# A change to a kernel

A Trainium2 kernel in Tile for eight cores. Each change is traced through the code before it is run; then its result is given, and at the end why.

## The inputs

From the reference program:

~~~python
kernel_name = 'mk_adj_resnorm_d2_adj_r2_282e44'
~~~

The reference program's inputs, by name, type and shape, before any split over the cores:

~~~text
x: bfloat16 [8, 1024, 128]
adj: bfloat16 [1024, 1024]
L0_gnn_W1: bfloat16 [128, 256]
L0_gnn_W2: bfloat16 [256, 512]
L0_gnn_W3: bfloat16 [512, 128]
L1_gnn_Wg0: bfloat16 [128, 128]
L1_gnn_bg0: bfloat16 [128]
L1_gnn_Wg1: bfloat16 [128, 128]
L1_gnn_bg1: bfloat16 [128]
L1_gnn_Wih: bfloat16 [4, 512, 128]
L1_gnn_Whh: bfloat16 [4, 512, 128]
L1_gnn_bih: bfloat16 [4, 512]
L1_gnn_bhh: bfloat16 [4, 512]
~~~

## The kernel

This version passes the check below.

~~~python
from contextlib import ExitStack
import concourse.bass as bass
import concourse.tile as tile
from concourse import mybir
from concourse.replica_groups import get_cc_xor_peer_info
ENG = mybir.EngineType
BF = mybir.dt.bfloat16
F32 = mybir.dt.float32
ACT = mybir.ActivationFunctionType
ALU = mybir.AluOpType
PSUM = bass.MemoryType.PSUM
P = 128
EPS = 1e-5
STREAMS = ((0, 384), (384, 768), (768, 1024))
GATES = (1, 0, 3, 2)
def input_shard_spec():
    return {"x": (("core_a", "core_b", "hbm"), None, None)}
def kernel(tc, ins, outs):
    nc = tc.nc
    out = outs[0]
    x, adj = ins["x"], ins["adj"]
    with (
        tc.tile_pool(name="const", bufs=1) as const,
        tc.tile_pool(name="work", bufs=2) as work,
        tc.tile_pool(name="cell", bufs=4) as cell,
    ):
        ones = const.tile([P, 512], BF, name="ones")
        nc.vector.memset(ones[:], 1.0)
        xs = const.tile([P, 8, P], BF, name="xs")
        for hf in range(2):
            nc.scalar.dma_start(
                out=xs[:, hf * 4:hf * 4 + 4, :], in_=x[0, hf * 512:hf * 512 + 512].rearrange("(t p) f -> p t f", p=P)
            )
        w1 = const.tile([P, 256], BF, name="w1")
        nc.scalar.dma_start(out=w1[:], in_=ins["L0_gnn_W1"][:, :])
        at = const.tile([P, 8, 1024], BF, name="at")
        wt = const.tile([P, 8, 1024], BF, name="wt")
        for nt in range(8):
            nc.sync.dma_start_transpose(
                out=at[:, :, nt * P:(nt + 1) * P], in_=adj[nt * P:(nt + 1) * P, :]
            )
        w2 = const.tile([P, 2, 512], BF, name="w2")
        nc.sync.dma_start(out=w2[:], in_=ins["L0_gnn_W2"].rearrange("(k p) h -> p k h", p=P))
        w3 = const.tile([P, 4, P], BF, name="w3")
        nc.sync.dma_start(out=w3[:], in_=ins["L0_gnn_W3"].rearrange("(k p) h -> p k h", p=P))
        wg = []
        for l in range(2):
            t = const.tile([P, P], BF, name=f"wg{l}")
            nc.sync.dma_start(out=t[:], in_=ins[f"L1_gnn_Wg{l}"][:, :])
            wg.append(t)
        bg0 = const.tile([P, P], BF, name="bg0")
        nc.sync.dma_start(out=bg0[:], in_=ins["L1_gnn_bg0"].rearrange("(o h) -> o h", o=1).to_broadcast([P, P]))
        bg1 = const.tile([P, P], BF, name="bg1")
        nc.gpsimd.memset(bg1[:], 0.0)
        nc.sync.dma_start(out=bg1[0:1, :], in_=ins["L1_gnn_bg1"].rearrange("(o h) -> o h", o=1))
        bg1_all = const.tile([P, P], BF, name="bg1_all")
        nc.sync.dma_start(out=bg1_all[:], in_=ins["L1_gnn_bg1"].rearrange("(o h) -> o h", o=1).to_broadcast([P, P]))
        wihT = const.tile([P, 1, 2048], BF, name="wihT")
        whhT = const.tile([P, 1, 1536], BF, name="whhT")
        nc.sync.dma_start_transpose(out=wihT[:], in_=ins["L1_gnn_Wih"].rearrange("s g h -> (s g) h"))
        nc.sync.dma_start_transpose(out=whhT[:], in_=ins["L1_gnn_Whh"][1:4].rearrange("s g h -> (s g) h"))
        bias = const.tile([P, 2048], BF, name="bias")
        nc.gpsimd.memset(bias[:], 0.0)
        nc.sync.dma_start(out=bias[0:1, :], in_=ins["L1_gnn_bih"].rearrange("(o s) g -> o (s g)", o=1))
        nc.sync.dma_start(out=bias[1:2, :], in_=ins["L1_gnn_bhh"].rearrange("(o s) g -> o (s g)", o=1))
        mhalf = const.tile([P, 8], F32, name="mhalf")
        nc.vector.memset(mhalf[:], -0.5)
        frac = const.tile([P, 1], BF, name="frac")
        nc.vector.memset(frac[:], 1.0 / P)
        ident = const.tile([P, P], BF, name="ident")
        nc.gpsimd.memset(ident[:], 1.0)
        nc.gpsimd.affine_select(
            out=ident[:], in_=ident[:], pattern=[[-1, P]], base=0, channel_multiplier=1,
            compare_op=ALU.is_equal, fill=0.0,
        )
        warm = work.tile([P, 1], BF, name="warm")
        nc.scalar.activation(warm[:], ones[:, 0:1], ACT.Sigmoid)
        mine = [const.tile([P, 2, P], BF, name=f"mine{i}") for i in range(4)]
        every = [const.tile([P, 8, 2, P], BF, name=f"every{i}") for i in range(4)]
        def centered(t, k, name):
            s = work.tile([P, k], F32, name="s" + name)
            for i in range(0, k, 2):
                nc.vector.tensor_reduce(
                    out=s[:, i:i + 2], in_=t[:, i:i + 2, :], axis=mybir.AxisListType.X, op=ALU.add, negate=True
                )
            nc.vector.tensor_scalar_mul(out=s[:], in0=s[:], scalar1=1.0 / P)
            c = const.tile([P, k, P], BF, name="c" + name)
            nc.gpsimd.tensor_tensor(
                out=c[:], in0=t[:], in1=s[:].rearrange("p (k o) -> p k o", o=1).to_broadcast([P, k, P]), op=ALU.add
            )
            return c
        yb = const.tile([P, 1024], BF, name="yb")
        sq = const.tile([P, 1024], BF, name="sq")
        u0 = const.tile([P, 8, P], BF, name="u0")
        rstd = const.tile([P, 8], F32, name="rstd")
        toss = const.tile([P, 2], F32, name="toss")
        h0T = const.tile([P, 1024], BF, name="h0T")
        u1 = const.tile([P, 8, P], BF, name="u1")
        x1T = const.tile([P, 1024], BF, name="x1T")
        epst = const.tile([P, 1], F32, name="epst")
        nc.vector.memset(epst[:], EPS)
        cmat = const.tile([P, P], BF, name="cmat")
        nc.gpsimd.tensor_scalar(out=cmat[:], in0=ident[:], scalar1=1.0 / P, scalar2=None, op0=ALU.subtract)
        H = const.tile([P, 1024], BF, name="H")
        last = const.tile([P, 256], BF, name="last")
        psum = ExitStack()
        banks = psum.enter_context(tc.tile_pool(name="banks", bufs=8, space=PSUM))
        if True:
            free = [banks.tile([P, 512], F32, name="bank") for _ in range(8)]
            a2p = [[free.pop(0) for nh in range(2)] for c in range(2)]
            def mm():
                free.append(free.pop(0))
                return free[-1]
            def take():
                return free.pop(0)
            ps = mm()
            for i in range(8):
                nc.tensor.matmul(ps[:], lhsT=ones[:, :P], rhs=ones[:], start=True, stop=True)
            h1 = const.tile([P, 8, 256], BF, name="h1")
            def layer2(i):
                for nh in range(i // 4 + 1):
                    hi = min(i + 1, nh * 4 + 4)
                    for c in range(2):
                        nc.tensor.matmul(
                            a2p[c][nh][:, :hi * P - nh * 512], lhsT=h1[:, i, c * P:(c + 1) * P],
                            rhs=wt[:, i, nh * 512:hi * P], start=i == nh * 4, stop=i == 7, skip_group_check=True,
                        )
                    if nh == i // 4:
                        for mt in range(i):
                            for c in range(2):
                                nc.tensor.matmul(
                                    a2p[c][nh][:, i * P - nh * 512:(i + 1) * P - nh * 512],
                                    lhsT=h1[:, mt, c * P:(c + 1) * P], rhs=wt[:, mt, i * P:(i + 1) * P],
                                    start=False, stop=False, skip_group_check=True,
                                )
            manual = ExitStack()
            manual.enter_context(tc.manual_schedule(engines={ENG.PE, ENG.Activation, ENG.DVE, ENG.Pool, ENG.SP}))
            a1s = [None] * 8
            def layer1(nt):
                ns = slice(nt * P, (nt + 1) * P)
                nc.vector.tensor_tensor(out=wt[:, :, ns], in0=at[:, :, ns], in1=at[:, :, ns], op=ALU.mult)
                ps = mm()
                for mt in range(8):
                    nc.tensor.matmul(ps[:, :P], lhsT=xs[:, mt, :], rhs=wt[:, mt, ns], start=mt == 0, stop=mt == 7)
                a1s[nt] = work.tile([P, P], BF, name="a1")
                nc.scalar.activation(a1s[nt][:], ps[:, :P], ACT.Copy)
            def expand1(nt):
                ps = mm()
                nc.tensor.matmul(ps[:, :256], lhsT=a1s[nt][:], rhs=w1[:], start=True, stop=True)
                nc.scalar.activation(h1[:, nt, :], ps[:, :256], ACT.Relu)
            for nt in range(8):
                layer1(nt)
                if nt:
                    expand1(nt - 1)
                if nt > 1:
                    layer2(nt - 2)
            expand1(7)
            layer2(6)
            layer2(7)
            xc = centered(xs, 8, "x")
            w3c = centered(w3, 4, "w")
            s3 = const.tile([P, 8, P], BF, name="s3")
            a2 = const.tile([P, 2, 1024], BF, name="a2")
            h2 = const.tile([P, 4, 1024], BF, name="h2")
            def evac_relu(eng, out, ps):
                if eng:
                    nc.vector.tensor_scalar_max(out=out, in0=ps, scalar1=0.0)
                else:
                    nc.scalar.activation(out, ps, ACT.Relu)
            def evac(eng, out, ps):
                if eng:
                    nc.vector.tensor_copy(out=out, in_=ps)
                else:
                    nc.scalar.activation(out, ps, ACT.Copy)
            def hidden(nh, hcs):
                ns = slice(nh * 512, nh * 512 + 512)
                for hc in hcs:
                    ps = mm()
                    for k in range(2):
                        nc.tensor.matmul(ps[:], lhsT=w2[:, k, hc * P:(hc + 1) * P], rhs=a2[:, k, ns], start=k == 0, stop=k == 1)
                    evac_relu(hc % 2, h2[:, hc, ns], ps[:])
            def support(nh):
                ps = mm()
                for q in range(4):
                    nt = nh * 4 + q
                    for k in range(4):
                        nc.tensor.matmul(
                            ps[:, q * P:(q + 1) * P], lhsT=h2[:, k, nt * P:(nt + 1) * P], rhs=w3c[:, k, :],
                            start=k == 0, stop=k == 3,
                        )
                evac(1 - nh, s3[:, nh * 4:nh * 4 + 4, :], ps[:].rearrange("p (a b) -> p a b", a=4))
            def aggregate(pt, lhs, w, lo, hi, mts, start=False):
                for mt in mts:
                    nc.tensor.matmul(
                        pt, lhsT=lhs[:, mt, :], rhs=w[:, mt, lo:hi], start=start and mt == 0, stop=mt == 7,
                        skip_group_check=True,
                    )
            for nh in range(2):
                for c in range(2):
                    evac(c, a2[:, c, nh * 512:nh * 512 + 512], a2p[c][nh][:])
            free += [t for pair in a2p for t in pair]
            hidden(0, range(4))
            hidden(1, range(4))
            support(0)
            support(1)
            nc.scalar.activation(toss[:, 0:1], s3[:, 4, 0:1], ACT.Sqrt, bias=epst[:], scale=0.0)
        yp = [None] * 4
        def third(nh, m0):
            for g in range(2):
                q = nh * 2 + g
                if m0 == 0:
                    yp[q] = mm()[:, :256]
                    for i in range(2):
                        nc.tensor.matmul(
                            yp[q][:, i * P:i * P + P], lhsT=xc[:, q * 2 + i, :], rhs=ident[:], start=i == 0, stop=False,
                            skip_group_check=True,
                        )
                aggregate(yp[q], s3, wt, q * 256, q * 256 + 256, range(m0, m0 + 4))
        def squares(q):
            nc.scalar.activation(sq[:, q * 256:q * 256 + 256], yp[q], ACT.Square)
        def plain(eng, q):
            evac(eng, yb[:, q * 256:q * 256 + 256], yp[q])
        def scale(nh):
            ts = slice(nh * 4, nh * 4 + 4)
            vp = mm()
            for q in range(4):
                lo = nh * 512 + q * P
                nc.tensor.matmul(vp[:, q:q + 1], lhsT=sq[:, lo:lo + P], rhs=frac[:], start=True, stop=True)
            nc.scalar.activation(rstd[:, ts], vp[:, :4], ACT.Sqrt, bias=epst[:])
            nc.vector.reciprocal(out=rstd[:, ts], in_=rstd[:, ts])
        def first_weights(nh):
            ps = mm()
            for q in range(4):
                lo = nh * 512 + q * P
                nc.tensor.matmul(ps[:, q * P:(q + 1) * P], lhsT=yb[:, lo:lo + P], rhs=wg[0][:], start=True, stop=True)
            for q in range(4):
                nt = nh * 4 + q
                nc.vector.scalar_tensor_tensor(
                    out=u0[:, nt, :], in0=ps[:, q * P:(q + 1) * P], scalar=rstd[:, nt:nt + 1], in1=bg0[:],
                    op0=ALU.mult, op1=ALU.add,
                )
        row = nc.dram_tensor("rstd_row", [1024], F32)
        rstd_all = const.tile([P, 1024], F32, name="rstd_all")
        def residual():
            nc.sync.dma_start(out=row[:].rearrange("(t p) -> p t", p=P), in_=rstd[:])
            nc.sync.dma_start(out=rstd_all[:], in_=row[:].rearrange("(o n) -> o n", o=1).to_broadcast([P, 1024]))
            nc.gpsimd.tensor_tensor(out=x1T[:], in0=yb[:], in1=rstd_all[:], op=ALU.mult)
        third(0, 0)
        third(0, 4)
        squares(0)
        plain(1, 1)
        squares(1)
        plain(1, 0)
        third(1, 0)
        scale(0)
        first_weights(0)
        third(1, 4)
        squares(2)
        squares(3)
        plain(0, 2)
        plain(1, 3)
        hp = [None] * 4
        def first(nh, m0, m1):
            for mt in range(m0, m1):
                for g in range(2):
                    q = nh * 2 + g
                    if mt == 0:
                        hp[q] = mm()[:, :256]
                    aggregate(hp[q], u0, at, q * 256, q * 256 + 256, (mt,), start=True)
        up = [None] * 4
        def second_bias(q):
            up[q] = mm()
            for i in range(2):
                nc.tensor.matmul(
                    up[q][:, i * P:i * P + P], lhsT=ones[:, :P], rhs=bg1[:], start=i == 0, stop=False,
                    skip_group_check=True,
                )
        def rectify(nh):
            for g in range(2):
                q = nh * 2 + g
                evac_relu(g, h0T[:, q * 256:q * 256 + 256], hp[q])
        def second_weights(nh):
            for g in range(2):
                q = nh * 2 + g
                plus = up[q] is None
                if plus:
                    up[q] = mm()
                for i in range(2):
                    nt = q * 2 + i
                    nc.tensor.matmul(
                        up[q][:, i * P:i * P + P], lhsT=h0T[:, nt * P:(nt + 1) * P], rhs=wg[1][:],
                        start=plus and i == 0, stop=True, skip_group_check=True,
                    )
                out, ps = u1[:, q * 2:q * 2 + 2, :], up[q][:, :256].rearrange("p (a b) -> p a b", a=2)
                if plus:
                    nc.vector.tensor_tensor(
                        out=out, in0=ps, in1=bg1_all[:].rearrange("p (o h) -> p o h", o=1).to_broadcast([P, 2, P]), op=ALU.add
                    )
                else:
                    evac(0, out, ps)
        first(0, 0, 4)
        scale(1)
        first_weights(1)
        residual()
        nc.scalar.activation(toss[:, 1:2], rstd[:, 4:5], ACT.Sigmoid)
        first(1, 0, 4)
        first(0, 4, 8)
        rectify(0)
        second_bias(1)
        first(1, 4, 7)
        second_weights(0)
        first(1, 7, 8)
        rectify(1)
        sp = [None] * 3
        def second(i, m0):
            lo, hi = STREAMS[i]
            if m0 == 0:
                sp[i] = take() if i == 2 else mm()
            aggregate(sp[i][:, :hi - lo], u1, at, lo, hi, range(m0, m0 + 4), start=m0 == 0)
        def settle(i, eng):
            lo, hi = STREAMS[i]
            evac_relu(eng, H[:, lo:hi], sp[i][:, :hi - lo])
        second(0, 0)
        second_weights(1)
        second(1, 0)
        slots = [(1, 0, q * 256, 256, {}) for q in range(4)]
        for p in (2, 3, 4):
            parts = STREAMS if p > 2 else [(q * 256, q * 256 + 256) for q in range(4)]
            states = [{} for _ in parts]
            slots += [(p, t, lo // p, hi // p - lo // p, st) for t in range(p) for (lo, hi), st in zip(parts, states)]
        last_slot = len(slots) - 1
        gate = [None] * len(slots)
        held = [None] * len(slots)
        tmp = [{} for _ in slots]
        def columns(i):
            p, t, w0, nw, _ = slots[i]
            return H[:, p * w0 + t:p * w0 + t + p * (nw - 1) + 1:p]
        def biases(i, first=True):
            p, t, w0, nw, _ = slots[i]
            if p == 1:
                held[i] = pair = [take() for _ in range(2)]
                view = pair[0].rearrange("p (a b) -> p a b", a=2)
                gate[i] = ([None, view[:, 0, :], view[:, 1, :], pair[1][:, :256]], view)
            else:
                held[i] = [take()]
                view = held[i][0].rearrange("p (a b) -> p a b", a=4)[:, :, :nw]
                gate[i] = ([view[:, s, :] for s in range(4)], view[:, 0 if t else 1:3, :])
            if first:
                for s in (0, 1, 2, 3)[t == 0:]:
                    bias_of(i, s)
        def bias_of(i, s):
            p, t, w0, nw, _ = slots[i]
            col = (p - 1) * 512 + GATES[s] * P
            nc.tensor.matmul(
                gate[i][0][s], lhsT=bias[:, col:col + P], rhs=ones[:, :nw], start=s == (t == 0) or (p == 1 and s == 3),
                stop=False, skip_group_check=True,
            )
        def inputs(i):
            p, t, w0, nw, _ = slots[i]
            late = held[i] is None
            if late:
                biases(i, False)
            for s in (0, 1, 2, 3)[t == 0:]:
                if late:
                    bias_of(i, s)
                col = (p - 1) * 512 + GATES[s] * P
                nc.tensor.matmul(
                    gate[i][0][s], lhsT=wihT[:, 0, col:col + P], rhs=columns(i), start=False, stop=t == 0,
                    skip_group_check=True,
                )
        def carried(i):
            p, t, w0, nw, st = slots[i]
            if t:
                for s in range(4):
                    col = (p - 2) * 512 + GATES[s] * P
                    nc.tensor.matmul(
                        gate[i][0][s], lhsT=whhT[:, 0, col:col + P], rhs=st["h"], start=False, stop=True,
                        skip_group_check=True,
                    )
        def gates(i):
            p, t, w0, nw, _ = slots[i]
            sg = tmp[i]["sg"] = cell.tile([P, 3, 256], BF, name="sg")
            gg = tmp[i]["gg"] = cell.tile([P, 256], BF, name="gg")
            nc.scalar.activation(sg[:, 0 if t else 1:3, :nw], gate[i][1], ACT.Sigmoid)
            nc.scalar.activation(gg[:, :nw], gate[i][0][3], ACT.Tanh)
            free.extend(held[i])
        def products(i):
            p, t, w0, nw, st = slots[i]
            sg, gg = tmp[i]["sg"], tmp[i]["gg"]
            c = tmp[i]["c"] = cell.tile([P, 256], BF, name="c")
            if t:
                fc = tmp[i]["fc"] = cell.tile([P, 256], BF, name="fc")
                ig = tmp[i]["ig"] = cell.tile([P, 256], BF, name="ig")
                nc.vector.tensor_tensor(out=fc[:, :nw], in0=sg[:, 0, :nw], in1=st["c"], op=ALU.mult)
                nc.vector.tensor_tensor(out=ig[:, :nw], in0=sg[:, 1, :nw], in1=gg[:, :nw], op=ALU.mult)
            else:
                nc.vector.tensor_tensor(out=c[:, :nw], in0=sg[:, 1, :nw], in1=gg[:, :nw], op=ALU.mult)
            st["c"] = c[:, :nw]
        def total(i):
            p, t, w0, nw, st = slots[i]
            if t:
                fc, ig = tmp[i]["fc"], tmp[i]["ig"]
                nc.vector.tensor_tensor(out=tmp[i]["c"][:, :nw], in0=fc[:, :nw], in1=ig[:, :nw], op=ALU.add)
        def squash(i):
            nw = slots[i][3]
            tmp[i]["tc"] = cell.tile([P, 256], BF, name="tc_")
            nc.scalar.activation(tmp[i]["tc"][:, :nw], tmp[i]["c"][:, :nw], ACT.Tanh)
        def output(i):
            p, t, w0, nw, st = slots[i]
            if t < p - 1:
                h = cell.tile([P, 256], BF, name="h")
                st["h"] = dst = h[:, :nw]
            else:
                dst = last[:, w0:w0 + nw] if p == 4 else columns(i)
            nc.vector.tensor_tensor(out=dst, in0=tmp[i]["sg"][:, 2, :nw], in1=tmp[i]["tc"][:, :nw], op=ALU.mult)
        zs, fin, mvs = [None] * 3, [None] * 5, [None] * 5
        def group(t, g):
            v = t[:].rearrange("p (a j q) -> p a q j", a=2, q=4)
            return v[:, :, 2, :] if g == 2 else v[:, g, 0:2, :]
        def quads(t, half):
            return t[:, half * 512:half * 512 + 512].rearrange("p (j q) -> p q j", q=4)
        def add_first(g):
            zs[g] = z = cell.tile([P, 2, 2, P], BF, name="z")
            nc.gpsimd.tensor_tensor(out=z[:, 0], in0=group(H, g), in1=group(x1T, g), op=ALU.add)
        def square_first(g):
            z = zs[g]
            nc.gpsimd.tensor_tensor(out=z[:, 1], in0=z[:, 0], in1=z[:, 0], op=ALU.mult)
        def rows_first(g):
            z = zs[g]
            ps = fin[g] = take().rearrange("p (a b) -> p a b", a=4)
            for r in range(2):
                nc.tensor.matmul(ps[:, r, :], lhsT=z[:, 0, r, :], rhs=cmat[:], start=True, stop=True)
            for r in range(2):
                for i in range(2):
                    nc.tensor.matmul(ps[:, 3, i * 4 + r:i * 4 + r + 1], lhsT=z[:, i, r, :], rhs=frac[:], start=True, stop=True)
        def variance_first(g):
            mv = mvs[g] = cell.tile([P, 4], F32, name="mv")
            ps = fin[g]
            nc.vector.tensor_copy(out=mv[:, :2], in_=ps[:, 3, 0:2])
            yield
            nc.vector.tensor_tensor(out=mv[:, :2], in0=mv[:, :2], in1=ps[:, 3, 0:2], op=ALU.mult)
            yield
            nc.vector.scalar_tensor_tensor(
                out=mv[:, :2], in0=ps[:, 3, 4:6], scalar=EPS, in1=mv[:, :2], op0=ALU.add, op1=ALU.subtract
            )
            yield
        def power(i, k):
            nc.gpsimd.tensor_tensor(out=mvs[i][:, :k], in0=mvs[i][:, :k], in1=mhalf[:, :k], op=ALU.pow)
        def scale_first(g):
            nc.vector.tensor_tensor(
                out=mine[g][:], in0=fin[g][:, 0:2, :],
                in1=mvs[g][:, :2].rearrange("p (a o) -> p a o", o=1).to_broadcast([P, 2, P]), op=ALU.mult,
            )
        def scale_third(half):
            nc.vector.tensor_scalar_mul(out=mine[2 + half][:, 0, :], in0=fin[2][:, half, :], scalar1=mvs[2][:, half:half + 1])
        def rows_last(half):
            ps = fin[3 + half] = take().rearrange("p (a b) -> p a b", a=4)
            nc.tensor.matmul(ps[:, 0, :], lhsT=quads(x1T, half)[:, 3, :], rhs=cmat[:], start=True, stop=False)
            nc.tensor.matmul(ps[:, 0, :], lhsT=last[:, half * P:half * P + P], rhs=cmat[:], start=False, stop=True)
        def variance_last(half):
            mvs[3 + half] = mv = cell.tile([P, 4], F32, name="mv")
            st = cell.tile([P, 6], F32, name="st")
            ag = cell.tile([P, 2], F32, name="ag")
            nc.vector.bn_stats(out=st[:], in_=fin[3 + half][:, 0, :])
            yield
            nc.vector.bn_aggr(out=ag[:], in_=st[:])
            yield
            if half:
                nc.scalar.activation(mv[:, 0:1], ag[:, 1:2], ACT.Sqrt, bias=epst[:])
                nc.vector.reciprocal(out=mv[:, 0:1], in_=mv[:, 0:1])
            else:
                nc.vector.tensor_scalar_add(out=mv[:, 0:1], in0=ag[:, 1:2], scalar1=EPS)
            yield
        def scale_last(half):
            nc.vector.tensor_scalar_mul(out=mine[2 + half][:, 1, :], in0=fin[3 + half][:, 0, :], scalar1=mvs[3 + half][:, 0:1])
        def gather(i):
            def dst(rk, half):
                t = out[rk].rearrange("r (h j q) f -> h j r q f", h=2, q=4)
                return t[half, :, :, 2:4] if i > 1 else t[half, :, :, 0:2]
            own, rest = mine[i], every[i]
            half = i % 2
            for j in {0: [0], 1: [1], 2: [2, 3], 3: []}[i]:
                nc.sync.dma_start(out=dst(slice(0, 1), j % 2)[:, 0], in_=mine[j][:])
            for arm in tc.SwitchCoreId([ENG.Pool, ENG.SP]):
                rk = arm.logical % 8
                if rk == 0:
                    if i == 0:
                        cc.wait_entry_barrier(synchronizes=[t[:] for t in every])
                    cc.wait_inc(cc.sems[i], 80, acquire=[rest[:, 1:8]])
                    nc.sync.dma_start(out=dst(slice(1, 8), half), in_=rest[:, 1:8])
                else:
                    peer = get_cc_xor_peer_info(arm.logical, rk, node_id_4=arm.node_id_4)
                    cc.remote_dma(
                        rest[:, rk], own[:], remote_sem=cc.sems[i], pid=peer.peer_pid,
                        routing_id=peer.peer_routing_id, dma_engine_mask=peer.peer_dma_mask,
                    )
        second(0, 4)
        settle(0, 1)
        second(1, 4)
        settle(1, 0)
        inputs(0)
        inputs(1)
        inputs(2)
        second(2, 0)
        second(2, 4)
        v = [variance_first(g) for g in range(3)]
        w = [variance_last(0), variance_last(1)]
        final = ExitStack()
        order = [0, 1, 2, 4, 3, 5, 6, 8, 7] + list(range(9, len(slots)))
        early = {10: [12, 13, 14], 11: [15], 12: [16, 17], 19: [21, 22, 23], 20: [24], 21: [25, 26]}
        behind = {1: [4], 2: [3], 4: [5], 3: [6, 8], 5: [9], 6: [7], 8: [10], 7: [11],
                  10: [12], 11: [13], 12: [14], 13: [15], 14: [16, 17], 15: [18], 16: [19], 17: [20],
                  19: [21], 20: [22], 21: [23], 22: [24], 23: [25, 26], 24: [27], 25: [28], 26: [29], 27: [30], 28: [31],
                  29: [32]}
        ready = set()
        def carry(i):
            if i not in ready:
                ready.add(i)
                carried(i)
        for n, i in enumerate(order):
            carry(i)
            gates(i)
            products(i)
            vs = {24: v[0], 25: v[1], 30: v[2]}.get(i)
            if i:
                squash(order[n - 1])
                if vs:
                    next(vs)
                output(order[n - 1])
                if vs:
                    next(vs)
            total(i)
            if i == 1:
                settle(2, 1)
                free.extend(sp[2:])
            if vs:
                next(vs)
            if i in (26, 27):
                scale_first(i - 26)
            if i in behind:
                carry(order[n + 1])
            for j in early.get(i, ()):
                biases(j)
            for j in behind.get(i, ()):
                inputs(j)
            if i == 20:
                cc = final.enter_context(
                    tc.collective(replica_groups=[list(range(8))], shared_outs=[t[:] for t in every], sems=4)
                )
                add_first(0)
                square_first(0)
            if i == 21:
                add_first(1)
                square_first(1)
            if i == 23:
                rows_first(0)
            if i == 24:
                power(0, 2)
                rows_first(1)
            if i == 25:
                power(1, 2)
            if i == 26:
                gather(0)
                add_first(2)
            if i == 27:
                gather(1)
                square_first(2)
            if i == 29:
                rows_first(2)
            if i == 30:
                power(2, 2)
            if i == 32:
                rows_last(0)
        squash(last_slot)
        next(w[0])
        next(w[0])
        output(last_slot)
        rows_last(1)
        next(w[0])
        power(3, 1)
        nc.scalar.activation(toss[:, 0:1], toss[:, 1:2], ACT.Sqrt, bias=epst[:], scale=0.0)
        scale_third(0)
        next(w[1])
        next(w[1])
        scale_third(1)
        scale_last(0)
        next(w[1])
        scale_last(1)
        gather(2)
        gather(3)
        final.close()
        manual.close()
        psum.close()
~~~

## The check

Each version is built for the chip and then run in the instruction-level simulator with its race detector on. The run must end, and the outputs must be finite and agree with the reference within bounds. A version can fail by a data race, a semaphore race, a deadlock, NaN or inf, wrong values, a read of memory that it has not written, or a refusal by the build. The simulator fills memory that was never written with NaN and refuses most reads of bytes that still belong to an earlier tile. Tile gives a tile its slot at its first write; tiles of one tag take their slots in the order in which the code first writes them, while other ready work may be reordered; a deadlock over slots is found when the kernel is built.

## Change 1, to the kernel above

~~~diff
--- before.py
+++ after.py
@@ -75,8 +75,8 @@
         )
         warm = work.tile([P, 1], BF, name="warm")
         nc.scalar.activation(warm[:], ones[:, 0:1], ACT.Sigmoid)
-        mine = [const.tile([P, 2, P], BF, name=f"mine{i}") for i in range(4)]
-        every = [const.tile([P, 8, 2, P], BF, name=f"every{i}") for i in range(4)]
+        mine = [const.tile([P, 2, P], BF, name=f"mine{i}") for i in range(5)]
+        every = [const.tile([P, 8, 2, P], BF, name=f"every{i}") for i in range(5)]
         def centered(t, k, name):
             s = work.tile([P, k], F32, name="s" + name)
             for i in range(0, k, 2):
@@ -413,7 +413,7 @@
             else:
                 dst = last[:, w0:w0 + nw] if p == 4 else columns(i)
             nc.vector.tensor_tensor(out=dst, in0=tmp[i]["sg"][:, 2, :nw], in1=tmp[i]["tc"][:, :nw], op=ALU.mult)
-        zs, fin, mvs = [None] * 3, [None] * 5, [None] * 5
+        zs, fin, mvs = [None] * 3, [None] * 6, [None] * 6
         def group(t, g):
             v = t[:].rearrange("p (a j q) -> p a q j", a=2, q=4)
             return v[:, :, 2, :] if g == 2 else v[:, g, 0:2, :]
@@ -425,75 +425,90 @@
         def square_first(g):
             z = zs[g]
             nc.gpsimd.tensor_tensor(out=z[:, 1], in0=z[:, 0], in1=z[:, 0], op=ALU.mult)
+        PARTS = ((0, 0), (96, 0), (160, 32))
         def rows_first(g):
-            z = zs[g]
+            z = zs[g][:].rearrange("p a b c -> p a (b c)")
             ps = fin[g] = take().rearrange("p (a b) -> p a b", a=4)
-            for r in range(2):
-                nc.tensor.matmul(ps[:, r, :], lhsT=z[:, 0, r, :], rhs=cmat[:], start=True, stop=True)
-            for r in range(2):
+            spans = [(w, 96) for w, _ in PARTS] if g == 2 else [(0, P), (P, P)]
+            for r, (w, k) in enumerate(spans):
+                nc.tensor.matmul(ps[:k, r, :], lhsT=z[:, 0, w:w + k], rhs=cmat[:], start=True, stop=True)
+            for r, (w, k) in enumerate(spans):
                 for i in range(2):
-                    nc.tensor.matmul(ps[:, 3, i * 4 + r:i * 4 + r + 1], lhsT=z[:, i, r, :], rhs=frac[:], start=True, stop=True)
+                    nc.tensor.matmul(ps[:k, 3, i * 4 + r:i * 4 + r + 1], lhsT=z[:, i, w:w + k], rhs=frac[:], start=True, stop=True)
         def variance_first(g):
-            mv = mvs[g] = cell.tile([P, 4], F32, name="mv")
-            ps = fin[g]
-            nc.vector.tensor_copy(out=mv[:, :2], in_=ps[:, 3, 0:2])
+            mvs[g] = cell.tile([P, 4], F32, name="mv")
+            k, n = (96, 3) if g == 2 else (P, 2)
+            mv, ps = mvs[g][:k, :n], fin[g][:k, 3]
+            nc.vector.tensor_copy(out=mv, in_=ps[:, 0:n])
             yield
-            nc.vector.tensor_tensor(out=mv[:, :2], in0=mv[:, :2], in1=ps[:, 3, 0:2], op=ALU.mult)
+            nc.vector.tensor_tensor(out=mv, in0=mv, in1=ps[:, 0:n], op=ALU.mult)
             yield
-            nc.vector.scalar_tensor_tensor(
-                out=mv[:, :2], in0=ps[:, 3, 4:6], scalar=EPS, in1=mv[:, :2], op0=ALU.add, op1=ALU.subtract
-            )
+            nc.vector.scalar_tensor_tensor(out=mv, in0=ps[:, 4:4 + n], scalar=EPS, in1=mv, op0=ALU.add, op1=ALU.subtract)
             yield
         def power(i, k):
-            nc.gpsimd.tensor_tensor(out=mvs[i][:, :k], in0=mvs[i][:, :k], in1=mhalf[:, :k], op=ALU.pow)
+            mv = mvs[i][:P if i < 2 else 96, :k]
+            nc.gpsimd.tensor_tensor(out=mv, in0=mv, in1=mhalf[:P if i < 2 else 96, :k], op=ALU.pow)
         def scale_first(g):
             nc.vector.tensor_tensor(
                 out=mine[g][:], in0=fin[g][:, 0:2, :],
                 in1=mvs[g][:, :2].rearrange("p (a o) -> p a o", o=1).to_broadcast([P, 2, P]), op=ALU.mult,
             )
-        def scale_third(half):
-            nc.vector.tensor_scalar_mul(out=mine[2 + half][:, 0, :], in0=fin[2][:, half, :], scalar1=mvs[2][:, half:half + 1])
-        def rows_last(half):
-            ps = fin[3 + half] = take().rearrange("p (a b) -> p a b", a=4)
-            nc.tensor.matmul(ps[:, 0, :], lhsT=quads(x1T, half)[:, 3, :], rhs=cmat[:], start=True, stop=False)
-            nc.tensor.matmul(ps[:, 0, :], lhsT=last[:, half * P:half * P + P], rhs=cmat[:], start=False, stop=True)
-        def variance_last(half):
-            mvs[3 + half] = mv = cell.tile([P, 4], F32, name="mv")
+        def scale_third(k):
+            nc.vector.tensor_scalar_mul(out=mine[2 + k][:96, 0, :], in0=fin[2][:96, k, :], scalar1=mvs[2][:96, k:k + 1])
+        def rows_last(k):
+            w = PARTS[k][0]
+            ps = fin[3 + k] = take().rearrange("p (a b) -> p a b", a=4)
+            nc.tensor.matmul(ps[:96, 0, :], lhsT=x1T[:, 4 * w + 3:4 * (w + 96):4], rhs=cmat[:], start=True, stop=False)
+            nc.tensor.matmul(ps[:96, 0, :], lhsT=last[:, w:w + 96], rhs=cmat[:], start=False, stop=True)
+        def variance_last(k):
+            mvs[3 + k] = cell.tile([P, 4], F32, name="mv")
+            mv = mvs[3 + k][:96, 0:1]
             st = cell.tile([P, 6], F32, name="st")
             ag = cell.tile([P, 2], F32, name="ag")
-            nc.vector.bn_stats(out=st[:], in_=fin[3 + half][:, 0, :])
+            nc.vector.bn_stats(out=st[:96], in_=fin[3 + k][:96, 0, :])
             yield
-            nc.vector.bn_aggr(out=ag[:], in_=st[:])
+            nc.vector.bn_aggr(out=ag[:96], in_=st[:96])
             yield
-            if half:
-                nc.scalar.activation(mv[:, 0:1], ag[:, 1:2], ACT.Sqrt, bias=epst[:])
-                nc.vector.reciprocal(out=mv[:, 0:1], in_=mv[:, 0:1])
+            if k == 2:
+                nc.scalar.activation(mv, ag[:96, 1:2], ACT.Sqrt, bias=epst[:96])
+                nc.vector.reciprocal(out=mv, in_=mv)
             else:
-                nc.vector.tensor_scalar_add(out=mv[:, 0:1], in0=ag[:, 1:2], scalar1=EPS)
+                nc.vector.tensor_scalar_add(out=mv, in0=ag[:96, 1:2], scalar1=EPS)
             yield
-        def scale_last(half):
-            nc.vector.tensor_scalar_mul(out=mine[2 + half][:, 1, :], in0=fin[3 + half][:, 0, :], scalar1=mvs[3 + half][:, 0:1])
+        def scale_last(k):
+            nc.vector.tensor_scalar_mul(out=mine[2 + k][:96, 1, :], in0=fin[3 + k][:96, 0, :], scalar1=mvs[3 + k][:96, 0:1])
         def gather(i):
-            def dst(rk, half):
-                t = out[rk].rearrange("r (h j q) f -> h j r q f", h=2, q=4)
-                return t[half, :, :, 2:4] if i > 1 else t[half, :, :, 0:2]
+            def dst(rk, i):
+                t = out[rk].rearrange("r (w q) f -> w r q f", q=4)
+                if i < 2:
+                    return t[i * P:i * P + P, :, 0:2]
+                w, off = PARTS[i - 2]
+                return t[w + off:w + 96, :, 2:4]
+            def rows(i):
+                return slice(0, P) if i < 2 else slice(PARTS[i - 2][1], 96)
             own, rest = mine[i], every[i]
-            half = i % 2
-            for j in {0: [0], 1: [1], 2: [2, 3], 3: []}[i]:
-                nc.sync.dma_start(out=dst(slice(0, 1), j % 2)[:, 0], in_=mine[j][:])
+            for j in {0: [0], 1: [1], 2: [2, 3], 3: [4], 4: []}[i]:
+                nc.sync.dma_start(out=dst(slice(0, 1), j)[:, 0], in_=mine[j][rows(j)])
             for arm in tc.SwitchCoreId([ENG.Pool, ENG.SP]):
                 rk = arm.logical % 8
                 if rk == 0:
                     if i == 0:
                         cc.wait_entry_barrier(synchronizes=[t[:] for t in every])
-                    cc.wait_inc(cc.sems[i], 80, acquire=[rest[:, 1:8]])
-                    nc.sync.dma_start(out=dst(slice(1, 8), half), in_=rest[:, 1:8])
+                    cc.wait_inc(cc.sems[i], 80, acquire=[rest[rows(i), 1:8]])
+                    nc.sync.dma_start(out=dst(slice(1, 8), i), in_=rest[rows(i), 1:8])
                 else:
                     peer = get_cc_xor_peer_info(arm.logical, rk, node_id_4=arm.node_id_4)
                     cc.remote_dma(
-                        rest[:, rk], own[:], remote_sem=cc.sems[i], pid=peer.peer_pid,
+                        rest[rows(i), rk], own[rows(i)], remote_sem=cc.sems[i], pid=peer.peer_pid,
                         routing_id=peer.peer_routing_id, dma_engine_mask=peer.peer_dma_mask,
+                        local_sem=cc.sems[5 + i],
                     )
+                    if i == 4:
+                        for j in range(5):
+                            cc.wait_inc(
+                                cc.sems[5 + j], bin(peer.peer_dma_mask).count("1"), acquire_for_writing=[mine[j][:]],
+                                block_collective=True,
+                            )
         second(0, 4)
         settle(0, 1)
         second(1, 4)
@@ -504,7 +519,7 @@
         second(2, 0)
         second(2, 4)
         v = [variance_first(g) for g in range(3)]
-        w = [variance_last(0), variance_last(1)]
+        w = [variance_last(k) for k in range(3)]
         final = ExitStack()
         order = [0, 1, 2, 4, 3, 5, 6, 8, 7] + list(range(9, len(slots)))
         early = {10: [12, 13, 14], 11: [15], 12: [16, 17], 19: [21, 22, 23], 20: [24], 21: [25, 26]}
@@ -521,7 +536,9 @@
             carry(i)
             gates(i)
             products(i)
-            vs = {24: v[0], 25: v[1], 30: v[2]}.get(i)
+            if i == last_slot:
+                next(w[0])
+            vs = {24: v[0], 25: v[1], 29: v[2]}.get(i)
             if i:
                 squash(order[n - 1])
                 if vs:
@@ -545,7 +562,7 @@
                 inputs(j)
             if i == 20:
                 cc = final.enter_context(
-                    tc.collective(replica_groups=[list(range(8))], shared_outs=[t[:] for t in every], sems=4)
+                    tc.collective(replica_groups=[list(range(8))], shared_outs=[t[:] for t in every], sems=10)
                 )
                 add_first(0)
                 square_first(0)
@@ -565,29 +582,37 @@
             if i == 27:
                 gather(1)
                 square_first(2)
+            if i == 28:
+                rows_first(2)
             if i == 29:
-                rows_first(2)
-            if i == 30:
-                power(2, 2)
+                power(2, 3)
+            if i == 31:
+                scale_third(0)
+                rows_last(0)
             if i == 32:
-                rows_last(0)
+                rows_last(1)
+                next(w[0])
+                next(w[0])
         squash(last_slot)
-        next(w[0])
-        next(w[0])
-        output(last_slot)
-        rows_last(1)
-        next(w[0])
         power(3, 1)
         nc.scalar.activation(toss[:, 0:1], toss[:, 1:2], ACT.Sqrt, bias=epst[:], scale=0.0)
-        scale_third(0)
+        next(w[1])
+        output(last_slot)
+        rows_last(2)
         next(w[1])
         next(w[1])
+        power(4, 1)
         scale_third(1)
         scale_last(0)
-        next(w[1])
+        gather(2)
+        next(w[2])
+        next(w[2])
         scale_last(1)
-        gather(2)
         gather(3)
+        scale_third(2)
+        next(w[2])
+        scale_last(2)
+        gather(4)
         final.close()
         manual.close()
         psum.close()
~~~

### Trace

1. The hunks, in order.
 - `mine` and `every` grow from 4 to 5 `const` tiles (512 and 4096 bytes per partition each).
 - `fin` and `mvs` grow to 6.
 - `PARTS` splits words into (0..96), (96..192) and (160..256, of which the last 64 are kept). The `*_first`/`*_last` helpers use 96 partitions for g=2, with three spans in one bank.
 - `gather` gets a new `dst`, a `rows(i)`, a new own-copy map `{0: [0], 1: [1], 2: [2, 3], 3: [4], 4: []}`, `local_sem=cc.sems[5 + i]`, and waits at i == 4.
 - `w` has three generators.
 - `next(w[0])` is added at `last_slot`; `v[2]` moves to i == 29.
 - `sems` goes from 4 to 10.
 - `rows_first(2)`, `power(2, 3)`, `scale_third(0)`, `rows_last(0)` and `rows_last(1)` move inside the loop; the tail is reordered with five gathers.

2. Space. The growth is 512 + 4096 = 4608 bytes per partition. The largest tenants are `at` and `wt` (32768 together), `every` (20480) and `cell` (about 23 KiB over four slots). All tiles together come to roughly 140 KiB, far below 208 KiB.

3. Does `take()` run dry with three more-or-less simultaneous `rows_last` banks? Before the loop, slots 0, 1, 2 hold six banks and `sp[2]` holds one, leaving 1 free.
 - After i=1 the count is 5 (two gate banks and `sp[2]` return, slot 4 takes one).
 - After i=21 it is 3, after 22 it is 4, and after 23 it is 5-1 = 4.
 - After 24: 4+1-1-1 = 3. It stays 3 through 27.
 - At 28: +1, slot 31 takes 1, `rows_first(2)` takes 1, leaving 2.
 - At 29: 2. At 30: 3. At 31: 4-1 = 3. At 32: 4-1 = 3. The tail's `rows_last(2)` leaves 2.
 No pop meets an empty list.

4. Do the g=2 shapes fit? `z` is viewed as `p a (b c)` with 256 words. Spans 0:96, 96:192 and 160:256 lie inside it. The outputs are `ps[:96, r, :]` for r = 0..2 and statistics in `ps[:96, 3, 0:3]` and `4:7`; column block 3 is not overwritten by r=2. Every one of these is a single `start=True, stop=True` matmul, so clearing bits harms no pending sum, since the Trainium skill's PSUM page says `first_mm` clears bits and not data. The VectorE readers take one PSUM tensor each. Closed.

5. Are the `rows_last` operands right? `x1T[:, 3:384:4]` has 96 elements, `387:768:4` has 96, and `643:1024:4` has 96 if the length rounds up. `columns` already relies on that: its stop is `p * (nw - 1) + 1` past the start, which gives `nw` only by rounding up. The `last` slices are 0:96, 96:192 and 160:256. Slots 30, 31 and 32 write `last` 0:96, 96:192 and 192:256. `output(30)` is in iteration 31 before `rows_last(0)`; `output(31)` is in iteration 32 before `rows_last(1)`; `output(32)` precedes `rows_last(2)`. All written before read.

6. Generators. `v[2]` advances three times in iteration 29, after `rows_first(2)` at 28, and `power(2, 3)` follows at the end of 29. `w[0]` advances once after `products(32)` (bank filled at 31) and twice at the end of 32; then `power(3, 1)`. `w[1]` advances once before and twice after `output(last_slot)`, then `power(4, 1)`. `w[2]` advances twice and later once. The `mv` tag has four slots: the fifth tile replaces `mvs[0]`, last read by `scale_first(0)` at 26, and the sixth replaces `mvs[1]`, last read at 27. No slot cycle.

7. Output addressing. `dst` views out as `w r q f`. Parts 2, 3, 4 write words 0:96, 96:192 and 192:256 at q 2:4; `rows` gives 0:96, 0:96 and 32:96. Shapes match (96 rows, 96 rows, 64 rows), with no overlap and no gap.

8. Semaphores. The receiver waits for 80 on `cc.sems[i]`, i = 0..4; local indices are 5..9, so ten suffice. Each sender's local wait expects the number of set bits in its mask. The internals of `remote_dma` are not printed, so whether its count depends on 64 or 96 rows is left open. The waits come after all five sends in the code, so they do not precede their own increments.

9. The own copies: does each `mine[j]` exist when `nc.sync.dma_start(out=dst(slice(0, 1), j)[:, 0], in_=mine[j][rows(j)])` is traced? The tail runs as follows:
 - `scale_third(1)` writes `mine[3][:96, 0, :]`.
 - `scale_last(0)` writes `mine[2][:96, 1, :]`; `scale_third(0)` wrote its half 0 at i=31.
 - `gather(2)` takes map entry `[2, 3]`. The copy of `mine[2][0:96]` is fully written. The copy of `mine[3][0:96]` reads both halves.
 - Then two `next(w[2])`, and only then `scale_last(1)`, the sole writer of `mine[3][:96, 1, :]`.
 So the copy of `mine[3]` reads a half with no earlier writer.

10. Could the earlier order have covered this? Before the change, `scale_last(1)` stood in front of `gather(2)`, so the paired `[2, 3]` copy was safe. The change moves `gather(2)` ahead of `scale_last(1)` but keeps the pair.

11. The next entry has the same shape. `gather(3)` copies `mine[4][32:96]`. The writers of `mine[4]` are `scale_third(2)` and `scale_last(2)`, both printed after `gather(3)`. So the whole tile is read before its first write, which is also the point where Tile would give it a slot.

12. Can scheduling rescue the reads? Tile takes dependencies from code order: a read in front of a write makes the write wait for the read, never the reverse. SP is in the manual schedule, so its order is the written one. The own copy stands outside `SwitchCoreId`, so every core executes it. The fault is independent of timing.

13. The remote sends are sound by comparison: `gather(2)` sends only `mine[2]`, `gather(3)` sends `mine[3]` after `scale_last(1)`, and `gather(4)` sends `mine[4]` after `scale_last(2)`. Only the local copies are early.

14. Ranking. The reads of `mine[3]` half 1 and of all of `mine[4]` are certain on every core and schedule. For `mine[4]` the first access in code order is a read of a tile with no slot, which may be rejected while building; otherwise the copies read never-written bytes. The cause in each case is a read of unwritten memory, so that is the forecast, with NaN in the output as the nearest alternative label. The semaphore question of step 8 is only possible and is met later.

Verdict before the run: it reads memory that it has not written, or goes out of bounds (chance of passing: 3 in 100).

### Result

The version read memory that it had not written, or went out of bounds.

~~~text
concourse.bass_interp.WorkerFailure: Worker process crashed during simulation: 5 (exit code 1), 7 (exit code 1)
Worker 5 raised RuntimeError: Attempt to read data for sbuf tensor mine3_155 (id: 28) accessed memory that's partially uninitialized
(The other workers' errors are in this exception's `raised`, and on stderr.)
~~~

## Trying a fix

Step 9 found it: `mine3_155` in worker 5's message is `mine[3]`, partly written when `gather(2)` copies it. Step 11 shows the same slip for `mine[4]` under `gather(3)`. A repair must copy each tile in its own gather. Worker 7's error is not printed.

~~~diff
--- before.py
+++ after.py
@@ -488,5 +488,5 @@
                 return slice(0, P) if i < 2 else slice(PARTS[i - 2][1], 96)
             own, rest = mine[i], every[i]
-            for j in {0: [0], 1: [1], 2: [2, 3], 3: [4], 4: []}[i]:
+            for j in [i]:
                 nc.sync.dma_start(out=dst(slice(0, 1), j)[:, 0], in_=mine[j][rows(j)])
             for arm in tc.SwitchCoreId([ENG.Pool, ENG.SP]):
~~~

Each own copy now follows both writers of its tile: `scale_last(0)`, `scale_last(1)` and `scale_last(2)` precede `gather(2)`, `gather(3)` and `gather(4)`. The rows copied are all written, and space, banks and slots are unchanged. The risk is a fault that the early read hid: the local counts of `cc.sems[5 + j]` taken from the mask, or the total of 80 for parts of 96 or 64 rows. Both look consistent, so a pass is likely. Chance of passing: 87 in 100.

The patched version passed the check.

The run confirms that the copies of `mine[3]` and `mine[4]` now follow their writers. It bears out the forecast's counts, a guess at left-out lines, for the simulator alone; the patched version was not run on a chip. The patch cures the fault and adds no wait beyond that of each copy for the writers of its own tile; the copies of `mine[3]` and `mine[4]` are each issued one gather later, and nothing else of the change is given up. The word "must" above is too strict: moving the scalings ahead of the early copies would also put each write before its read. The part for `mine[4]` was not tested alone.

## Why change 1 failed

The check's own text decides the case: a read of memory that the version has not written fails it. The dependencies that Tile takes from code order never make a copy wait for a write that the code prints after it. Before the change, `scale_last(1)` stood in front of `gather(2)` and protected the paired copy.

On a chip (not run) the harm is real: core-local rows of `out` would receive whatever SBUF held, and nothing copies those rows again, since `rk == 0` stores only `1:8`.

The trace in hindsight. The forecast was right. Steps 9 and 12 decided it.

Step 1 is false where it says that `rows_first(2)`, `power(2, 3)` and `rows_last(0)` move inside the loop: these calls (the second as `power(2, 2)`) already stood there, at 29, 30 and 32, and move to 28, 29 and 31. Of the five calls that it names, only `scale_third(0)` and `rows_last(1)` enter the loop. The new tail has three gathers, not five, since `gather(0)` and `gather(1)` stay in the loop. Steps 11 and 14 overstate the read of `mine[4]`: its copy reads rows 32 to 95, not the whole tile. None of these slips touches the forecast.

The failing run does not itself settle step 11, since the printed message does not name the fifth tile; the code alone shows that fault. Step 8's count for `remote_dma` rested on left-out lines; the patched version keeps those waits and passed, so the doubt closes for the simulator alone.

To carry over. When copies or sends are moved ahead of later writes, check each tile that a copy names, alone or in a batch: every byte that it reads and that its own core writes needs its writer earlier in code order.
